# A change to a kernel

A Trainium2 kernel in Tile for eight cores. Each change is traced through the code before it is run; then its result is given, and at the end why.

## The inputs

From the reference program:

~~~python
kernel_name = 'mk_audio_tower_d1_tok_audfeat768_r4_2f3e78'
~~~

The reference program's inputs, by name, type and shape, before any split over the cores:

~~~text
x: bfloat16 [4, 750, 192]
L0_tok_gamma: bfloat16 [192]
L0_tok_beta: bfloat16 [192]
L0_tok_w: bfloat16 [192]
L0_tok_b: bfloat16 [1]
L0_attn_Wq: bfloat16 [192, 192]
L0_attn_Wk: bfloat16 [192, 192]
L0_attn_Wv: bfloat16 [192, 192]
L0_attn_Wproj: bfloat16 [192, 192]
L0_ffn_Wg: bfloat16 [192, 8]
L0_ffn_W1: bfloat16 [8, 192, 768]
L0_ffn_b1: bfloat16 [8, 768]
L0_ffn_W2: bfloat16 [8, 768, 192]
L0_ffn_b2: bfloat16 [8, 192]
~~~

## The kernel

This version passes the check below.

~~~python
import contextlib
import numpy as np
import ml_dtypes
import concourse.bass as bass
import concourse.tile as tile
from concourse import mybir
F32 = mybir.dt.float32
BF = mybir.dt.bfloat16
F16 = mybir.dt.float16
U32 = mybir.dt.uint32
OP = mybir.AluOpType
ACTF = mybir.ActivationFunctionType
NB, N, D, KEEP = 4, 750, 192, 525
PT, NCH = 125, 6
NH, HD = 12, 16
C = 528
Q = 264
E, DF, NM = 8, 768, 6
DG = D + 16
class Half:
    def __init__(self, name, j0, n, T, chunks):
        self.name, self.j0, self.n, self.T, self.TP, self.chunks = name, j0, n, T, n // T, chunks
HA = Half("A", 0, 128, 1, (0, 1))
HB = Half("B", 128, 136, 2, (2, 3, 4))
def input_shard_spec():
    return {"x": (("core_a", "core_b"), None, None)}
def _consts():
    bf = ml_dtypes.bfloat16
    fold = np.zeros((128, 128), np.float32)
    for k in range(128):
        for m in range(128):
            if k // 32 == m // 32 and k % 16 == m % 16:
                fold[k, m] = 1
    i2 = np.concatenate([np.eye(64), np.eye(64)], 0).astype(np.float32)
    perm = np.zeros((192, 384), np.float32)
    for h in range(NH):
        base = (h // 4) * 128 + (h % 4) * 32
        for d in range(HD):
            perm[h * 16 + d, base + d] = 1
            if d % 2 == 0:
                perm[h * 16 + d + 1, base + 16 + d] = -1
            else:
                perm[h * 16 + d - 1, base + 16 + d] = 1
    permk = np.zeros((128, 768), np.float32)
    permk[:96, :384] = perm[:96]
    permk[:96, 384:] = perm[96:]
    io8 = np.tile(np.arange(8, dtype=np.float32)[None], (128, 1))
    cb = np.concatenate([permk, fold, i2, io8], 1).astype(bf)
    tab = np.zeros((8, 128, 592), np.float16)
    cs = np.zeros((8, 128, C), np.float32)
    freq = 1.0 / 10000.0 ** (np.arange(8, dtype=np.float32) / 8)
    for pid in range(8):
        h = pid % 2
        pos = np.arange(C) ^ h
        tab[pid, :, :C] = pos
        tab[pid, :, C:] = pos[:128, None] <= (2 * np.arange(64) + h)[None, :]
        ang = pos[None, :].astype(np.float32) * freq[:, None].astype(np.float32)
        for s in range(4):
            for d in range(16):
                cs[pid, 32 * s + d] = np.cos(ang[d // 2])
                cs[pid, 32 * s + 16 + d] = np.sin(ang[d // 2])
    return cb, tab, cs
def weave(*plan):
    for gen, k in plan:
        i = 0
        while k is None or i < k:
            if next(gen, "end") == "end":
                break
            i += 1
def run(gen):
    for _ in gen:
        pass
def kernel(tc, ins, outs):
    nc = tc.nc
    out = outs[0]
    cb_np, tab_np, cs_np = _consts()
    d_cb = nc.inline_tensor(cb_np, name="cst_bf")
    d_tab = nc.inline_tensor(tab_np, name="cst_tab")
    d_cs = nc.inline_tensor(cs_np, name="cst_cs")
    MM = nc.tensor.matmul
    st = contextlib.ExitStack()
    with st:
        con = st.enter_context(tc.sbuf_pool(name="con", bufs=1))
        wk = st.enter_context(tc.sbuf_pool(name="wk", bufs=1))
        ps = st.enter_context(tc.psum_pool(name="ps", bufs=1))
        def sbank(p, name):
            return ps.tile([p, 512], F32, name=name, tag="s", bufs=4)
        def bank(p, name, tag):
            return ps.tile([p, 512], F32, name=name, tag=tag, bufs=1)
        everyA = con.tile([HA.TP, 8, D], BF, name="everyA")
        everyB = con.tile([HB.TP, 2, 8, D], BF, name="everyB")
        xg = con.tile([PT, NCH, DG], BF, name="xg")
        x = xg[:, :, 0:D]
        xsrc = ins["x"][0].rearrange("(c p) d -> p c d", p=PT)
        nc.sync.dma_start(out=x[:, 0:3, :], in_=xsrc[:, 0:3, :])
        nc.scalar.dma_start(out=x[:, 3:6, :], in_=xsrc[:, 3:6, :])
        gcol = con.tile([96, 2, 2], BF, name="gcol")
        nc.sync.dma_start(out=gcol[:, 0, :], in_=ins["L0_tok_gamma"][:].rearrange("(k p) -> p k", p=96))
        nc.sync.dma_start(out=gcol[:, 1, :], in_=ins["L0_tok_w"][:].rearrange("(k p) -> p k", p=96))
        wgn = con.tile([96, 2, 8], BF, name="wgn")
        nc.sync.dma_start(out=wgn[:], in_=ins["L0_ffn_Wg"][:, :].rearrange("(k p) e -> p k e", p=96))
        pid = nc.sync.partition_id()
        cb = con.tile([128, cb_np.shape[1]], BF, name="cb")
        wqkv = {}
        for nm in ("Wk", "Wq", "Wv", "Wproj"):
            wqkv[nm] = con.tile([96, 2, D], BF, name=nm)
        def wload(nm):
            nc.sync.dma_start(out=wqkv[nm][:], in_=ins["L0_attn_" + nm][:, :].rearrange("(k p) d -> p k d", p=96))
        wload("Wk")
        nc.sync.dma_start(out=cb[:], in_=d_cb[:, :])
        tab = con.tile([128, 592], F16, name="tab")
        nc.sync.dma_start(out=tab[:], in_=d_tab[bass.ds(pid, 1), :, :].rearrange("a p f -> (a p) f"))
        wload("Wq")
        wload("Wv")
        cs = con.tile([128, C], F32, name="cs")
        nc.sync.dma_start(out=cs[:], in_=d_cs[bass.ds(pid, 1), :, :].rearrange("a p f -> (a p) f"))
        wload("Wproj")
        b2s = con.tile([8, D], BF, name="b2s")
        nc.sync.dma_start(out=b2s[:], in_=ins["L0_ffn_b2"][:, :])
        w1a = con.tile([128, E, DF], BF, name="w1a")
        w1b = con.tile([128, E, DF], BF, name="w1b")
        w2 = con.tile([128, E, NM, D], BF, name="w2")
        for g in range(4):
            es = slice(2 * g, 2 * g + 2)
            nc.sync.dma_start(out=w1a[:, es, :], in_=ins["L0_ffn_W1"][es, 0:128, :].rearrange("e p f -> p e f"))
            nc.sync.dma_start(out=w1b[0:64, es, :], in_=ins["L0_ffn_W1"][es, 128:192, :].rearrange("e p f -> p e f"))
            for e in (2 * g, 2 * g + 1):
                nc.sync.dma_start(out=w2[:, e, :, :], in_=ins["L0_ffn_W2"][e].rearrange("(m p) d -> p m d", p=128))
        perm = cb[:96, 0:768].rearrange("p (k f) -> p k f", k=2)
        fold = cb[:, 768:896]
        i2 = cb[:, 896:960]
        iota8 = cb[:, 960:968]
        iota = tab[:PT, 0:C]
        mask = tab[:, C:C + 64]
        ident = con.tile([128, 128], BF, name="ident")
        nc.gpsimd.memset(ident[:], 0.0)
        nc.gpsimd.affine_select(out=ident[:], in_=ident[:], pattern=[[1, 128]], compare_op=OP.not_equal,
                                fill=1.0, base=0, channel_multiplier=-1)
        warm = con.tile([1, 8], F32, name="warm")
        nc.vector.memset(warm[:], 0.0)
        nc.scalar.activation(out=warm[:], in_=warm[:], func=ACTF.Erf)
        dummy = con.tile([128, 512], BF, name="dummy")
        nc.vector.memset(dummy[:], 0.0)
        onesb = con.tile([128, 128], BF, name="onesb")
        nc.vector.memset(onesb[:], 1.0)
        mones = con.tile([PT, 1], BF, name="mones")
        nc.vector.memset(mones[:], -1.0)
        nc.vector.memset(w1b[64:128, 0:4, :], 0.0)
        mhalf = con.tile([128, NCH], F32, name="mhalf")
        nc.vector.memset(mhalf[:], -0.5)
        identf = con.tile([PT, PT], F32, name="identf")
        nc.gpsimd.tensor_copy(out=identf[:], in_=ident[:PT, :PT])
        rbase = con.tile([PT, NCH], F32, name="rbase")
        nc.gpsimd.iota(rbase[:], pattern=[[PT, NCH]], base=0, channel_multiplier=1, allow_small_or_imprecise_dtypes=True)
        vx = con.tile([128, 5, NH, 32], BF, name="vx")
        xn2s = {}
        for H in (HA, HB):
            xn2s[H] = con.tile([H.TP, H.T, 256], BF, name="xn2" + H.name)
        front = tc.manual_schedule(engines={mybir.EngineType.PE, mybir.EngineType.Activation, mybir.EngineType.DVE, mybir.EngineType.Pool})
        front.__enter__()
        pw = bank(128, "pwarm", "z")
        def busy(k):
            for _ in range(k):
                MM(pw[:], lhsT=dummy[:, 0:128], rhs=dummy[:], start=True, stop=True)
        busy(5)
        def heat(p, k, w=512):
            for _ in range(k):
                MM(p[:, 0:w], lhsT=dummy[:, 0:p.shape[0]], rhs=dummy[:, 0:w], start=True, stop=True)
        xt = con.tile([96, 2, N], BF, name="xt")
        gw32 = wk.tile([96, 2], F32, name="gw32")
        gwr = wk.tile([96, 2, 2], BF, name="gwr")
        bst = wk.tile([PT, NCH, 6], F32, name="bst")
        mv = wk.tile([PT, NCH, 2], F32, name="mv")
        for hf in range(2):
            p = [sbank(96, "pxt") for _ in range(2)]
            for c in range(3):
                for io in range(2):
                    MM(p[io][:, PT * c:PT * c + PT], lhsT=x[:, 3 * hf + c, 96 * io:96 * io + 96], rhs=ident[:PT, :PT], start=True, stop=True)
            for io in range(2):
                nc.scalar.copy(out=xt[:, io, 375 * hf:375 * hf + 375], in_=p[io][:, 0:375])
            for c in range(3):
                nc.vector.bn_stats(out=bst[:, 3 * hf + c, :], in_=x[:, 3 * hf + c, :])
            if hf == 0:
                nc.vector.tensor_tensor(out=gw32[:], in0=gcol[:, 0, :], in1=gcol[:, 1, :], op=OP.mult)
                nc.vector.tensor_copy(out=gwr[:, :, 0], in_=gw32[:])
                nc.vector.tensor_tensor(out=gwr[:, :, 1], in0=gw32[:], in1=gwr[:, :, 0], op=OP.subtract)
            busy(2)
        for c in range(NCH):
            nc.vector.bn_aggr(out=mv[:, c, :], in_=bst[:, c, :])
        pd = bank(PT, "pd", "m")
        for c in [NCH] + list(range(NCH)):
            for io in range(2):
                l = xt[:, io, PT * c:PT * c + PT] if c < NCH else onesb[:96, 0:PT]
                MM(pd[:, 2 * c:2 * c + 2], lhsT=l, rhs=gwr[:, io, :], start=(io == 0), stop=(io == 1))
        busy(4)
        ve = wk.tile([PT, NCH], F32, name="ve")
        nc.vector.tensor_scalar(out=ve[:], in0=mv[:, :, 1], scalar1=1e-5, scalar2=None, op0=OP.add)
        rv = wk.tile([PT, NCH], F32, name="rv")
        nc.vector.reciprocal(out=rv[:], in_=ve[:])
        dcp = wk.tile([PT, NCH + 1, 2], F32, name="dcp")
        nc.vector.tensor_copy(out=dcp[:].rearrange("p a b -> p (a b)"), in_=pd[:, 0:14])
        ds = wk.tile([PT, NCH + 1], F32, name="ds")
        nc.vector.tensor_tensor(out=ds[:], in0=dcp[:, :, 0], in1=dcp[:, :, 1], op=OP.add)
        nd = wk.tile([PT, NCH], F32, name="nd")
        nc.vector.scalar_tensor_tensor(out=nd[:], in0=mv[:, :, 0], scalar=ds[:, NCH:NCH + 1], in1=ds[:, 0:NCH], op0=OP.mult, op1=OP.subtract)
        dr = wk.tile([PT, NCH], F32, name="dr")
        nc.vector.scalar_tensor_tensor(out=dr[:], in0=nd[:], scalar=-1.0, in1=rv[:], op0=OP.mult, op1=OP.mult)
        ab = wk.tile([PT, NCH], F32, name="ab")
        nc.vector.scalar_tensor_tensor(out=ab[:], in0=nd[:], scalar=-1.0, in1=nd[:], op0=OP.mult, op1=OP.max)
        key = wk.tile([PT, NCH], F32, name="key")
        nc.vector.tensor_tensor(out=key[:], in0=ab[:], in1=dr[:], op=OP.mult)
        nkey = wk.tile([PT, NCH], F32, name="nkey")
        nc.vector.tensor_scalar(out=nkey[:], in0=key[:], scalar1=-1.0, scalar2=None, op0=OP.mult)
        def split(dst, src):
            nc.vector.tensor_copy(out=dst[:, :, 0:8], in_=src)
            nc.vector.tensor_tensor(out=dst[:, :, 8:16], in0=src, in1=dst[:, :, 0:8], op=OP.subtract)
        pg = bank(96, "pg", "Y")
        for k in range(2):
            MM(pg[:, 0:8], lhsT=onesb[:96, 0:96], rhs=wgn[:, k, :], start=(k == 0), stop=(k == 1))
        wgc = wk.tile([96, 2, 8], F32, name="wgc")
        nc.vector.scalar_tensor_tensor(out=wgc[:], in0=pg[:, 0:8].unsqueeze(1).to_broadcast([96, 2, 8]), scalar=-1.0 / D, in1=wgn[:], op0=OP.mult, op1=OP.add)
        wgh = wk.tile([96, 2, 16], BF, name="wgh")
        split(wgh, wgc[:])
        wpt = con.tile([96, 2, DG], BF, name="wpt")
        rstd = wk.tile([PT, NCH], F32, name="rstd")
        nc.gpsimd.tensor_tensor(out=rstd[:], in0=ve[:], in1=mhalf[:PT, :], op=OP.pow)
        nmr = wk.tile([PT, NCH], F32, name="nmr")
        nc.gpsimd.tensor_tensor(out=nmr[:], in0=mv[:, :, 0], in1=rstd[:], op=OP.mult)
        nc.gpsimd.tensor_scalar(out=nmr[:], in0=nmr[:], scalar1=-1.0, scalar2=None, op0=OP.mult)
        nc.gpsimd.memset(vx[:], 1.0)
        kps = [sbank(PT, "kps") for _ in range(2)]
        kv = [k[:].rearrange("p (c b) -> p c b", b=128)[:, :, 0:PT] for k in kps]
        for c in reversed(range(NCH)):
            MM(kv[c // 4][:, c % 4, :], lhsT=key[:, c:c + 1].to_broadcast([PT, PT]), rhs=identf[:], start=True, stop=True)
        sbc = wk.tile([PT, NCH, PT], F32, name="sbc")
        xn = con.tile([PT, NCH, D], BF, name="xn")
        def norm(c):
            nc.scalar.activation(out=xn[:, c, :], in_=x[:, c, :], func=ACTF.Identity, bias=nmr[:, c:c + 1], scale=rstd[:, c:c + 1])
        norm(0)
        nc.scalar.copy(out=sbc[:, 4:6, :], in_=kv[1][:, 0:2, :])
        norm(1)
        nc.scalar.copy(out=sbc[:, 0:4, :], in_=kv[0])
        G = wk.tile([PT, NCH, NCH, PT], BF, name="G")
        U = wk.tile([PT, NCH, PT], BF, name="U")
        acc = wk.tile([PT, NCH], F32, name="acc")
        for c in reversed(range(NCH)):
            nc.vector.tensor_scalar(out=G[:, c, c:NCH, :], in0=sbc[:, c:NCH, :], scalar1=key[:, c:c + 1], scalar2=0.0,
                                    op0=OP.is_gt, op1=OP.add, accum_out=acc[:, c:c + 1])
        for lo in (3, 0):
            for c in range(lo, lo + 3):
                nc.scalar.activation(out=U[:, c, :], in_=sbc[:, c, :], func=ACTF.Sign, bias=nkey[:, c:c + 1])
            nc.scalar.activation(out=U[:, lo:lo + 3, :], in_=U[:, lo:lo + 3, :], func=ACTF.Square)
            nc.gpsimd.affine_select(out=U[:, lo:lo + 3, :], in_=U[:, lo:lo + 3, :], pattern=[[0, 3], [1, PT]], compare_op=OP.is_gt, fill=0.0, base=0, channel_multiplier=-1)
        for c in range(2, NCH):
            norm(c)
        nc.gpsimd.memset(w1b[64:128, 4:8, :], 0.0)
        nc.sync.dma_start(out=w1b[64:65, :, :], in_=ins["L0_ffn_b1"][:, :].unsqueeze(0))
        for H in (HA, HB):
            nc.gpsimd.memset(xn2s[H][:, :, 192:193], 1.0)
            nc.gpsimd.memset(xn2s[H][:, :, 193:256], 0.0)
        def stack_w(nm):
            w = wqkv[nm]
            p = [sbank(96, "pw") for _ in range(2)]
            o = con.tile([96, 2, 384], BF, name="st" + nm)
            for io in range(2):
                for k in range(2):
                    MM(p[io][:, 0:384], lhsT=w[:, k, 96 * io:96 * io + 96], rhs=perm[:, k, :], start=(k == 0), stop=(k == 1))
                nc.scalar.copy(out=o[:, io, :], in_=p[io][:, 0:384])
            return o
        def transpose_w(nm, o, tag):
            p = bank(96, "pt" + nm, tag)
            for io in range(2):
                for k in range(2):
                    MM(p[:, 192 * io + 96 * k:192 * io + 96 * k + 96], lhsT=wqkv[nm][:, k, 96 * io:96 * io + 96], rhs=ident[:96, :96], start=True, stop=True)
            nc.scalar.copy(out=o, in_=p[:, 0:384].rearrange("p (a b) -> p a b", a=2))
        wks = stack_w("Wk")
        wqs = stack_w("Wq")
        wvt = con.tile([96, 2, D], BF, name="wvt")
        transpose_w("Wv", wvt[:], "h")
        transpose_w("Wproj", wpt[:, :, 0:D], "Y")
        pr = bank(PT, "pr", "m")
        for k in range(2):
            for ko in range(2):
                MM(pr[:96, 32 + 16 * k:48 + 16 * k], lhsT=wqkv["Wproj"][:, ko, 96 * k:96 * k + 96], rhs=wgh[:, ko, :], start=(ko == 0), stop=(ko == 1))
        for c in range(NCH):
            for io in range(2):
                MM(pr[:, 128 + 16 * c:144 + 16 * c], lhsT=xt[:, io, PT * c:PT * c + PT], rhs=wgh[:, io, :], start=(io == 0), stop=(io == 1))
        first = True
        for c in reversed(range(NCH)):
            for c2 in range(c + 1, NCH):
                MM(pr[:, c2:c2 + 1], lhsT=G[:, c, c2, :], rhs=mones[:], start=first, stop=False, skip_group_check=True)
                first = False
            if c == 1:
                busy(1)
                for cc_ in (3, 4, 5, 0, 1, 2):
                    MM(pr[:, cc_:cc_ + 1], lhsT=U[:, cc_, :], rhs=mones[:], start=False, stop=False, skip_group_check=True)
            elif c:
                busy(1 if c > 3 else 2 if c == 2 else 1)
        busy(2)
        rb = wk.tile([PT, NCH], F32, name="rb")
        nc.vector.tensor_tensor(out=rb[:], in0=acc[:], in1=rbase[:], op=OP.add)
        rank = wk.tile([PT, NCH], F32, name="rank")
        nc.vector.tensor_tensor(out=rank[:], in0=pr[:, 0:NCH], in1=rb[:], op=OP.add)
        P = con.tile([PT, NCH, C], BF, name="P")
        for lo, hi in ((0, 256), (256, C)):
            for c in range(NCH):
                nc.vector.tensor_scalar(out=P[:, c, lo:hi], in0=iota[:, lo:hi], scalar1=rank[:, c:c + 1], scalar2=None, op0=OP.is_equal)
        front.__exit__(None, None, None)
        xnt = con.tile([96, 2, C], BF, name="xnt")
        kt = con.tile([128, 3, C], BF, name="kt")
        qt = con.tile([128, 3, Q], BF, name="qt")
        def permute(H):
            c0, nc_ = 2 * H.j0, 2 * H.n
            if H is HA:
                p = [sbank(96, "px") for _ in range(2)]
                for c in range(NCH):
                    for io in range(2):
                        MM(p[io][:, 0:nc_], lhsT=xn[:, c, 96 * io:96 * io + 96], rhs=P[:, c, c0:c0 + nc_], start=(c == 0), stop=(c == NCH - 1))
                nc.scalar.copy(out=xnt[:, 0, c0:c0 + nc_], in_=p[0][:, 0:nc_])
                nc.scalar.copy(out=xnt[:, 1, c0:c0 + nc_], in_=p[1][:, 0:nc_])
                heat(bank(128, "heat", "z"), 2)
                return
            p = [bank(96, "px", "m"), bank(96, "px", "h")]
            for io in range(2):
                for c in range(NCH):
                    MM(p[io][:, 0:nc_], lhsT=xn[:, c, 96 * io:96 * io + 96], rhs=P[:, c, c0:c0 + nc_], start=(c == 0), stop=(c == NCH - 1))
                    if c == 2:
                        yield
                nc.scalar.copy(out=xnt[:, io, c0:c0 + nc_], in_=p[io][:, 0:nc_])
                yield
        def qkv(H):
            c0, nc_, n = 2 * H.j0, 2 * H.n, H.n
            p = sbank(128, "pqa") if H is HA else bank(128, "pqa", "z")
            for j in range(3):
                for io in range(2):
                    MM(p[:, n * j:n * j + n], lhsT=wqs[:, io, 128 * j:128 * j + 128], rhs=xnt[:, io, c0:c0 + nc_:2], start=(io == 0), stop=(io == 1))
            qa = wk.tile([128, 3, n], BF, name="qa", tag="qa", bufs=2)
            nc.vector.tensor_tensor(out=qa[:], in0=p[:, 0:3 * n].rearrange("p (a b) -> p a b", a=3),
                                    in1=cs[:, c0:c0 + nc_:2].unsqueeze(1).to_broadcast([128, 3, n]), op=OP.mult)
            yield
            for j in range(3):
                p = bank(128, "pk", "m") if H is HB and j == 0 else sbank(128, "pk")
                for io in range(2):
                    MM(p[:, 0:nc_], lhsT=wks[:, io, 128 * j:128 * j + 128], rhs=xnt[:, io, c0:c0 + nc_], start=(io == 0), stop=(io == 1))
                nc.vector.tensor_tensor(out=kt[:, j, c0:c0 + nc_], in0=p[:, 0:nc_], in1=cs[:, c0:c0 + nc_], op=OP.mult)
            yield
            pf = bank(128, "pq", "z")
            MM(pf[:, 0:3 * n], lhsT=fold, rhs=qa[:].rearrange("p a b -> p (a b)"), start=True, stop=True)
            nc.scalar.copy(out=qt[:, :, H.j0:H.j0 + n], in_=pf[:, 0:3 * n].rearrange("p (a b) -> p a b", a=3))
            yield
            pv = bank(128, "pvv", "Y") if H is HA else sbank(128, "pvv")
            for i, c in enumerate(H.chunks[:2]):
                for io in range(2):
                    MM(pv[:, D * i:D * i + D], lhsT=xnt[:, io, 128 * c:128 * c + 128], rhs=wvt[:, io, :], start=(io == 0), stop=(io == 1))
            for i, c in enumerate(H.chunks[:2]):
                nc.scalar.copy(out=vx[:, c, :, 0:16], in_=pv[:, D * i:D * i + D].rearrange("p (h d) -> p h d", h=NH))
            if len(H.chunks) > 2:
                pv = bank(128, "pv4", "z")
                for io in range(2):
                    MM(pv[0:16, 0:D], lhsT=xnt[:, io, 512:528], rhs=wvt[:, io, :], start=(io == 0), stop=(io == 1))
                nc.scalar.copy(out=vx[0:16, 4, :, 0:16], in_=pv[0:16, 0:D].rearrange("p (h d) -> p h d", h=NH))
            yield
        def router_terms():
            wpg = wk.tile([96, 2, 8], F32, name="wpg")
            nc.vector.reduce_sum(out=wpg[:], in_=pr[:96, 32:64].rearrange("p (k s e) -> p k e s", k=2, s=2), axis=mybir.AxisListType.X)
            split(wpt[:, :, D:DG], wpg[:])
            xwg = wk.tile([PT, NCH, 8], F32, name="xwg")
            nc.vector.reduce_sum(out=xwg[:], in_=pr[:, 128:224].rearrange("p (k s e) -> p k e s", k=NCH, s=2), axis=mybir.AxisListType.X)
            split(xg[:, :, D:DG], xwg[:])
        def behind(inst, first):
            tc.add_manual_dep(inst.ins, first.ins.name, mybir.DependencyInfo(mybir.DependencyClass.NoSync, mybir.DependencyReason.DATA), reason="order")
        def attention(H, S):
            n = H.n
            last = H.chunks[-1]
            todo = [(c, sp) for c in range(last + 1) for sp in range(2)]
            def geo(c):
                q0 = max(H.j0, 64 * c)
                return q0, H.j0 + n - q0, (128 if c < 4 else 16)
            def weights(c, sp):
                q0, m, nk = geo(c)
                p = [sbank(128, "psc") for _ in range(2)]
                for j in range(3):
                    for s in range(2):
                        r = 32 * (2 * sp + s)
                        MM(p[s][:nk, j * m:j * m + m], lhsT=kt[r:r + 32, j, 128 * c:128 * c + nk], rhs=qt[r:r + 32, j, q0:q0 + m], start=True, stop=True)
                w32s = []
                for s in range(2):
                    w32 = wk.tile([128, 3, m], F32, name="w32", tag="w32", bufs=6)
                    nc.scalar.activation(out=w32[:nk].rearrange("p a b -> p (a b)"), in_=p[s][:nk, 0:3 * m], func=ACTF.Erf, scale=0.25)
                    w32s.append(w32)
                return c, w32s
            def finish(c, w32s):
                q0, m, nk = geo(c)
                ws = []
                dg = min(64, m) if 64 * c >= H.j0 else 0
                for w32 in w32s:
                    w = wk.tile([128, 3, m], BF, name="w", tag="w", bufs=12)
                    if m > dg:
                        eng = nc.gpsimd if H is HA else nc.vector
                        i = eng.tensor_scalar(out=w[:nk, :, dg:m], in0=w32[:nk, :, dg:m], scalar1=1.0, scalar2=None, op0=OP.add)
                        if "after" in S and H is HB:
                            behind(i, S["after"])
                    if dg:
                        i = nc.vector.scalar_tensor_tensor(out=w[:nk, :, 0:dg], in0=w32[:nk, :, 0:dg], scalar=1.0,
                                                           in1=mask[:nk, 0:dg].unsqueeze(1).to_broadcast([nk, 3, dg]), op0=OP.add, op1=OP.mult)
                        if "after" in S:
                            behind(i, S["after"])
                    ws.append(w)
                return ws
            def av(c, ws):
                if "Y" not in S:
                    S["Y"] = bank(128, "Y", "Y")
                Y = S["Y"]
                q0, m, nk = geo(c)
                for j in range(3):
                    for sl in range(4):
                        MM(Y[32 * sl:32 * sl + 32, j * n + q0 - H.j0:j * n + n], lhsT=vx[:nk, c, 4 * j + sl, :], rhs=ws[sl][:nk, j, :],
                           start=(c == 0 and j == 0), stop=(c == last), tile_position=(0, 32 * sl), skip_group_check=True)
            held = []
            kept = []
            def score(keep=False):
                if todo:
                    kept.append(weights(*todo.pop(0)))
                    if not keep:
                        late()
            def late():
                while kept:
                    held.append(finish(*kept.pop(0)))
            done = []
            def mix():
                if len(held) >= 2:
                    av(len(done), held.pop(0) + held.pop(0))
                    done.append(1)
            return score, mix, late
        def chain_begin(H, S):
            T, TP = H.T, H.TP
            h = bank(TP, "hps", "h")
            S["h"] = h
            for t in range(T):
                for c in range(NCH):
                    a = 2 * (H.j0 + t)
                    MM(h[:, DG * t:DG * t + DG], lhsT=P[:, c, a:a + 2 * T * (TP - 1) + 1:2 * T], rhs=xg[:, c, :],
                       start=(t == 0 and c == 0), stop=False, skip_group_check=True)
                yield
        def chain(H, S, heats):
            T, TP, n, nm = H.T, H.TP, H.n, H.name
            Y = S["Y"]
            ysb = wk.tile([128, 3, n], BF, name="ysb" + nm)
            nc.scalar.copy(out=ysb[:].rearrange("p a b -> p (a b)"), in_=Y[:, 0:3 * n])
            yield
            pt = [bank(TP, "pty", "m" if t == 0 else "Y") for t in range(T)]
            heat(pt[0], heats[0])
            for t in range(T):
                for j in range(3):
                    MM(pt[t][:, 128 * j:128 * j + 128], lhsT=ysb[:, j, t::T], rhs=ident[:], start=True, stop=True)
            den = wk.tile([TP, T, NH], F32, name="den" + nm)
            pv = [pt[t][:, 0:384].rearrange("p (h x) -> p h x", x=32) for t in range(T)]
            for t in range(T):
                nc.vector.tensor_scalar(out=den[:, t, :], in0=pv[t][:, :, 16], scalar1=1e-6, scalar2=None, op0=OP.max)
            rec = wk.tile([TP, T, NH], F32, name="rec" + nm)
            nc.vector.reciprocal(out=rec[:], in_=den[:])
            yn = wk.tile([TP, T, D], BF, name="yn" + nm)
            for t in range(T):
                nc.vector.tensor_tensor(out=yn[:, t, :].rearrange("p (h d) -> p h d", h=NH), in0=pv[t][:, :, 0:16],
                                        in1=rec[:, t, :].unsqueeze(2).to_broadcast([TP, NH, 16]), op=OP.mult)
            yield
            p = bank(96, "pyt", "z" if H is HA else "m")
            heat(p, heats[1])
            for k in range(2):
                for t in range(T):
                    o = n * k + TP * t
                    MM(p[:, o:o + TP], lhsT=yn[:, t, 96 * k:96 * k + 96], rhs=ident[:TP, :TP], start=True, stop=True)
            yt = wk.tile([96, 2, n], BF, name="yt" + nm)
            nc.scalar.copy(out=yt[:].rearrange("p a b -> p (a b)"), in_=p[:, 0:2 * n])
            yield
            h = S["h"]
            for t in range(T):
                for k in range(2):
                    MM(h[:, DG * t:DG * t + DG], lhsT=yt[:, k, TP * t:TP * t + TP], rhs=wpt[:, k, :], start=False, stop=(k == 1), skip_group_check=True)
            bs = wk.tile([TP, T, 6], F32, name="bs" + nm)
            mv2 = wk.tile([TP, T, 2], F32, name="mv2" + nm)
            for t in range(T):
                nc.vector.bn_stats(out=bs[:, t, :], in_=h[:, DG * t:DG * t + D])
            for t in range(T):
                nc.vector.bn_aggr(out=mv2[:, t, :], in_=bs[:, t, :])
            ve2 = wk.tile([TP, T], F32, name="ve2" + nm)
            nc.vector.tensor_scalar(out=ve2[:], in0=mv2[:, :, 1], scalar1=1e-5, scalar2=None, op0=OP.add)
            rs2 = wk.tile([TP, T], F32, name="rs2" + nm)
            nc.gpsimd.tensor_tensor(out=rs2[:], in0=ve2[:], in1=mhalf[:TP, 0:T], op=OP.pow)
            hv = h[:, 0:DG * T].rearrange("p (t c) -> p t c", t=T)
            lg = wk.tile([TP, T, 8], F32, name="lg" + nm)
            nc.vector.reduce_sum(out=lg[:], in_=hv[:, :, D:DG].rearrange("p t (s e) -> p t e s", s=2), axis=mybir.AxisListType.X)
            hsb = con.tile([TP, T, D], F32, name="hsb" + nm)
            S["hsb"] = hsb
            nc.scalar.copy(out=hsb[:], in_=hv[:, :, 0:D])
            m8 = wk.tile([TP, T, 8], F32, name="m8" + nm)
            ix = wk.tile([TP, T, 8], U32, name="ix" + nm)
            for t in range(T):
                nc.vector.max(out=m8[:, t, :], in_=lg[:, t, :])
            for t in range(T):
                nc.vector.max_index(out=ix[:, t, :], in_max=m8[:, t, :], in_values=lg[:, t, :])
            df = wk.tile([TP, T], F32, name="df" + nm)
            nc.vector.tensor_tensor(out=df[:], in0=m8[:, :, 0], in1=m8[:, :, 1], op=OP.subtract)
            ixf = wk.tile([TP, T, 2], F32, name="ixf" + nm)
            nc.vector.tensor_copy(out=ixf[:], in_=ix[:, :, 0:2])
            eq = wk.tile([TP, T, 2, 8], F32, name="eq" + nm)
            nc.vector.tensor_tensor(out=eq[:], in0=ixf[:].unsqueeze(3).to_broadcast([TP, T, 2, 8]),
                                    in1=iota8[:TP, :].unsqueeze(1).unsqueeze(1).to_broadcast([TP, T, 2, 8]), op=OP.is_equal)
            dz = wk.tile([TP, T], F32, name="dz" + nm)
            idz = nc.vector.tensor_tensor(out=dz[:], in0=df[:], in1=rs2[:], op=OP.mult)
            sg = wk.tile([TP, 2, T], F32, name="sg" + nm)
            nc.scalar.activation(out=sg[:, 0, :], in_=dz[:], func=ACTF.Sigmoid)
            nc.scalar.activation(out=sg[:, 1, :], in_=dz[:], func=ACTF.Sigmoid, scale=-1.0)
            xn2 = xn2s[H]
            for t in range(T):
                ixn = nc.vector.tensor_scalar(out=xn2[:, t, 0:192], in0=hsb[:, t, :], scalar1=mv2[:, t, 0:1], scalar2=rs2[:, t:t + 1], op0=OP.subtract, op1=OP.mult)
                behind(ixn, idz)
            cwa = wk.tile([TP, T, 2, 8], F32, name="cwa" + nm)
            cw = wk.tile([TP, T, 8], BF, name="cw" + nm)
            nc.vector.tensor_tensor(out=cwa[:], in0=eq[:], in1=sg[:].rearrange("p i t -> p t i").unsqueeze(3).to_broadcast([TP, T, 2, 8]), op=OP.mult)
            nc.vector.tensor_tensor(out=cw[:], in0=cwa[:, :, 0, :], in1=cwa[:, :, 1, :], op=OP.add)
            yield
            dg = con.tile([TP, T, E, TP], BF, name="dg" + nm)
            xe = con.tile([128, E, 2, n], BF, name="xe" + nm)
            S["xe"] = xe
            for e0 in range(0, E, 2):
                eng = nc.vector if e0 == 0 else nc.gpsimd
                i = eng.tensor_tensor(out=dg[:, :, e0:e0 + 2, :], in0=cw[:, :, e0:e0 + 2].unsqueeze(3).to_broadcast([TP, T, 2, TP]),
                                  in1=ident[:TP, :TP].unsqueeze(1).unsqueeze(1).to_broadcast([TP, T, 2, TP]), op=OP.mult)
                if e0 == 0:
                    S["dg"] = i
            for e in range(E):
                p = bank(128, "pe", "m") if e % 2 == 0 else sbank(128, "pe") if H is HA else bank(128, "pe", "Y")
                for i in range(2):
                    for t in range(T):
                        o = n * i + TP * t
                        MM(p[:, o:o + TP], lhsT=xn2[:, t, 128 * i:128 * i + 128], rhs=dg[:, t, e, :], start=True, stop=True)
                o = xe[:, e].rearrange("p a b -> p (a b)")
                if e % 2 == 0:
                    nc.scalar.copy(out=o, in_=p[:, 0:2 * n])
                else:
                    nc.vector.tensor_copy(out=o, in_=p[:, 0:2 * n])
                if e == 1:
                    p = bank(8, "pct", "m" if H is HA else "Y")
                    for t in range(T):
                        MM(p[:, TP * t:TP * t + TP], lhsT=cw[:, t, :], rhs=ident[:TP, :TP], start=True, stop=True)
                    cwt = con.tile([8, n], BF, name="cwt" + nm)
                    S["cwt"] = cwt
                    nc.vector.tensor_copy(out=cwt[:], in_=p[:, 0:n])
                if e % 2 == 1:
                    yield
        def moe(H, S):
            T, TP, n, nm = H.T, H.TP, H.n, H.name
            xe, hsb = S["xe"], S["hsb"]
            hT = {}
            def up(e):
                p = [sbank(128, "hp") for _ in range(2)]
                h = wk.tile([128, NM, n], BF, name="hT", tag="hT", bufs=3)
                for m in range(NM):
                    for k in range(2):
                        for c in range(2):
                            w = (w1a if k == 0 else w1b)[:, e, 128 * m + 64 * c:128 * m + 64 * c + 64]
                            r = xe[:, e, k, :]
                            MM(p[m // 3][64 * c:64 * c + 64, n * (m % 3):n * (m % 3) + n], lhsT=w, rhs=r, start=(m % 3 == 0 and k == 0), stop=(k == 1),
                               tile_position=(0, 64 * c), skip_group_check=True)
                    if m % 2 == 1 and m < 5:
                        yield
                nc.scalar.activation(out=h[:, 0:3, :].rearrange("p a b -> p (a b)"), in_=p[0][:, 0:3 * n], func=ACTF.Relu)
                if H is HA and e > 2:
                    nc.scalar.activation(out=h[:, 3:6, :].rearrange("p a b -> p (a b)"), in_=p[1][:, 0:3 * n], func=ACTF.Relu)
                else:
                    nc.vector.tensor_scalar(out=h[:, 3:6, :].rearrange("p a b -> p (a b)"), in0=p[1][:, 0:3 * n], scalar1=0.0, scalar2=None, op0=OP.max)
                hT[e] = h
            def down(e):
                h = hT[e]
                if e == 0:
                    S["z"] = bank(128, "z", "z")
                z = S["z"]
                for g in range(0, NM, 2):
                    for m, d in ((g, 0), (g, 1), (g + 1, 0), (g + 1, 1), (g, 2), (g + 1, 2)):
                        o = 64 * (d if d < 2 else m % 2)
                        zz = z[o:o + 64, 0:n] if d < 2 else z[o:o + 64, n:2 * n]
                        MM(zz, lhsT=w2[:, e, m, 64 * d:64 * d + 64], rhs=h[:, m, :], start=(e == 0 and m == 0 and d < 2), stop=False,
                           tile_position=(0, o), skip_group_check=True)
                    if g < 4:
                        yield
            yield from up(0)
            yield
            for e in range(1, E):
                yield from up(e)
                yield
                yield from down(e - 1)
                yield
            yield from down(E - 1)
            z = S["z"]
            for d in range(3):
                o = 64 * (d % 2)
                zz = z[o:o + 64, 0:n] if d < 2 else z[o:o + 64, n:2 * n]
                MM(zz, lhsT=b2s[:, 64 * d:64 * d + 64], rhs=S["cwt"][:], start=False, stop=True, tile_position=(0, o), skip_group_check=True)
            yield "z"
            zs = wk.tile([128, 2, n], BF, name="zs" + nm)
            nc.scalar.copy(out=zs[:, 0, :], in_=z[:, 0:n])
            nc.vector.tensor_copy(out=zs[:, 1, :], in_=z[:, n:2 * n])
            fin = con.tile([TP, T, D], BF, name="fin" + nm)
            p = bank(TP, "pf", "m")
            for t in range(T):
                MM(p[:, D * t:D * t + 128], lhsT=zs[:, 0, TP * t:TP * t + TP], rhs=ident[:], start=True, stop=True)
                MM(p[:, D * t + 128:D * t + 192], lhsT=zs[:, 1, TP * t:TP * t + TP], rhs=i2, start=True, stop=True)
            nc.vector.tensor_tensor(out=fin[:].rearrange("p a b -> p (a b)"), in0=p[:, 0:D * T], in1=hsb[:].rearrange("p a b -> p (a b)"), op=OP.add)
            S["fin"] = fin
            yield
        with tc.collective(replica_groups=[list(range(8))], shared_outs=[everyA[:], everyB[:]], sems=2) as cc:
            SA, SB = {}, {}
            middle = tc.manual_schedule(engines={mybir.EngineType.PE})
            middle.__enter__()
            run(permute(HA))
            pB, qA, qB = permute(HB), qkv(HA), qkv(HB)
            warmer = []
            def newheat(tag):
                warmer.append(bank(128, "heat", tag))
            def onheat():
                heat(warmer[-1], 1)
            def latew():
                SB["after"] = SA["dg"]
                late()
                del SB["after"]
            def go(*gens):
                for g in gens:
                    if callable(g):
                        g()
                    else:
                        next(g, None)
            PA, VA, _ = attention(HA, SA)
            PB, VB, late = attention(HB, SB)
            cA, cB = chain(HA, SA, (0, 0, 0, 0)), chain(HB, SB, (0, 0, 0, 0))
            mA = moe(HA, SA)
            router_terms()
            hA, hB = chain_begin(HA, SA), chain_begin(HB, SB)
            steps = {"a": cA, "b": cB, "p": pB, "t": qA, "q": qB, "S": PA, "W": VA, "P": PB, "V": VB, "M": mA, "g": hA, "h": hB, "n": lambda: newheat("m"), "N": lambda: newheat("Y"), "K": lambda: PB(True), "w": latew, "d": onheat}
            for one in ("ttpptppStSqSgSWWaqaqNddPPaddPaddPVqhKhnddaVKwMMMVPaPMMMVaPPMMMaVMMM"
                        "bMbMMMbMMMbMMMMMMMMMMMMMMMMbMbMMMbMMMb"):
                with tc.high_priority(200) if one in "abW" else contextlib.nullcontext():
                    go(steps[one])
            run(cA)
            run(cB)
            while next(mA) != "z":
                pass
            mb = moe(HB, SB)
            for _ in range(3):
                next(mb)
            run(mA)
            inc = cc.remote_dma_broadcast_einops(everyA[:], SA["fin"][:, 0, :], remote_sem=cc.sems[0], repeat="R p f -> S p R f")
            for _ in range(11):
                next(mb)
            cc.wait_inc(cc.sems[0], inc, acquire=[everyA[:]])
            nc.sync.dma_start(out=out[:, 0:256, :].rearrange("b (p h) d -> p b (h d)", h=2), in_=everyA[:].rearrange("p (b h) d -> p b (h d)", h=2))
            run(mb)
            inc = 0
            for t in range(2):
                inc += cc.remote_dma_broadcast_einops(everyB[:, t], SB["fin"][:, t, :], remote_sem=cc.sems[1], repeat="R p f -> S p R f")
            middle.__exit__(None, None, None)
            cc.wait_inc(cc.sems[1], inc, acquire=[everyB[:]])
        for t in range(2):
            eng = nc.sync if t == 0 else nc.scalar
            eng.dma_start(out=out[:, 256:524, :].rearrange("b (p t h) d -> t p b (h d)", t=2, h=2)[t], in_=everyB[0:67, t].rearrange("p (b h) d -> p b (h d)", h=2))
        nc.sync.dma_start(out=out[:, 524, :].unsqueeze(0), in_=everyB[67:68, 0, 0:8:2, :])
~~~

## The check

Each version is built for the chip and then run in the instruction-level simulator with its race detector on. The run must end, and the outputs must be finite and agree with the reference within bounds. A version can fail by a data race, a semaphore race, a deadlock, NaN or inf, wrong values, a read of memory that it has not written, or a refusal by the build. The simulator fills memory that was never written with NaN and refuses most reads of bytes that still belong to an earlier tile. Tile gives a tile its slot at its first write; tiles of one tag take their slots in the order in which the code first writes them, while other ready work may be reordered; a deadlock over slots is found when the kernel is built. The race detector takes semaphore waits and drains, with what follows from them, as order. Queue order serves between TensorE's matmuls and transposes, except in the row-tile case below; on another engine it does not order a compute instruction's write after an earlier compute instruction's read, whatever the distance. It also counts as data races, when nothing orders them, two engines on one PSUM bank and 32-partition quadrant, reads included; two matmuls from different row tiles of one tiling mode into one bank and quadrant; and two Pool instructions in which different Q7 cores both read or both write the same 16 partitions, the cores being counted from each operand's start partition. A wait on an engine's compute instruction covers its earlier compute instructions. Most reads of SBUF or PSUM bytes last written under another tensor's name are refused, padding included.

## Change 1, to the kernel above

~~~diff
--- before.py
+++ after.py
@@ -348,14 +348,14 @@
             MM(pf[:, 0:3 * n], lhsT=fold, rhs=qa[:].rearrange("p a b -> p (a b)"), start=True, stop=True)
             nc.scalar.copy(out=qt[:, :, H.j0:H.j0 + n], in_=pf[:, 0:3 * n].rearrange("p (a b) -> p a b", a=3))
             yield
-            pv = bank(128, "pvv", "Y") if H is HA else sbank(128, "pvv")
+            pv = bank(128, "pvv", "Y" if H is HA else "z")
             for i, c in enumerate(H.chunks[:2]):
                 for io in range(2):
                     MM(pv[:, D * i:D * i + D], lhsT=xnt[:, io, 128 * c:128 * c + 128], rhs=wvt[:, io, :], start=(io == 0), stop=(io == 1))
             for i, c in enumerate(H.chunks[:2]):
                 nc.scalar.copy(out=vx[:, c, :, 0:16], in_=pv[:, D * i:D * i + D].rearrange("p (h d) -> p h d", h=NH))
             if len(H.chunks) > 2:
-                pv = bank(128, "pv4", "z")
+                pv = bank(128, "pv4", "m")
                 for io in range(2):
                     MM(pv[0:16, 0:D], lhsT=xnt[:, io, 512:528], rhs=wvt[:, io, :], start=(io == 0), stop=(io == 1))
                 nc.scalar.copy(out=vx[0:16, 4, :, 0:16], in_=pv[0:16, 0:D].rearrange("p (h d) -> p h d", h=NH))
@@ -637,7 +637,7 @@
             router_terms()
             hA, hB = chain_begin(HA, SA), chain_begin(HB, SB)
             steps = {"a": cA, "b": cB, "p": pB, "t": qA, "q": qB, "S": PA, "W": VA, "P": PB, "V": VB, "M": mA, "g": hA, "h": hB, "n": lambda: newheat("m"), "N": lambda: newheat("Y"), "K": lambda: PB(True), "w": latew, "d": onheat}
-            for one in ("ttpptppStSqSgSWWaqaqNddPPaddPaddPVqhKhnddaVKwMMMVPaPMMMVaPPMMMaVMMM"
+            for one in ("ttpptppStSqSgSWWaqaqNddPPaddPaPVKqhKaVwMMMhPVaPMMMVaPPMMMaVMMM"
                         "bMbMMMbMMMbMMMMMMMMMMMMMMMMbMbMMMbMMMb"):
                 with tc.high_priority(200) if one in "abW" else contextlib.nullcontext():
                     go(steps[one])
~~~

### Trace

1. The diff, in order.
 - Hunk 1a: HB's `pvv` moves from tag "s" (4 banks) to tag "z" (1 bank). HA's stays on "Y".
 - Hunk 1b: `pv4`, 16 partitions by 192 columns, moves from "z" to "m".
 - Hunk 2: the step string drops `n` and four `d`, puts both `K` before the fifth `a`, and delays the second `h` until after the first `MMM`.

2. Step counts. After `WW` the new tail is `aqaqNddPPaddPaPVKqhKaVwMMMhPVaPMMMVaPPMMMaVMMM`. `a` occurs 2+1+1+1+1+1+1 = 8 times, as before. HB scores are four `P`, two `K`, then four `P`: 10, which equals `todo` (5 chunks by 2). `V` occurs five times, for chunks 0 to 4. `h` occurs twice, one for each t of HB. `q` occurs four times, and `M` still comes in four groups of three. No stage is lost.

3. Does each `V` find its two held entries? `mix` does nothing silently when `len(held) >= 2` fails.
 - PP, P, P fill held with c0, c0, c1, c1. First `V` takes c0.
 - K and K keep c2 sp0 and sp1 in `kept`. Second `V` takes c1, then `w` moves c2 into held.
 - `P` adds c3 sp0, and the third `V` takes the c2 pair. The next `P` completes c3 for the fourth `V`.
 - PP gives c4 for the fifth. All five run before the first `b`, so `Y = S["Y"]` is complete.

4. Does `latew` find `SA["dg"]`? The yields of `chain` place ysb at a1, yn at a2, yt at a3, cw at a4, and dg with e=0,1 at a5. Five `a` precede `w`, so `S["dg"] = i` has run. That instruction and HB's `finish` are both on VectorE, and dg needs only cw and ident. No cycle arises from `behind`.

5. Tag "z": `pqa` of HB, `pq` of HB, `pyt` of HA (a3), then the new `pvv`, then `S["z"]` in down(0). `pyt`'s reader is the yt copy, which needs only earlier matmuls. `pvv` is read by two scalar copies into vx, with no need of later PE work. down(0) is the third `MMM`, well after the fourth `q`. The order closes.

6. Tag "m": `px` and `pk` of HB, `pty` of HA (a2), the new `pv4` (fourth q), then `pe` e=0 and `pct` in a5. `pty` is read by den and yn, both issued in a2. `pv4`'s copy reads `pv[0:16, 0:D]`, exactly the bytes written. The heat tile that formerly stood here had no reader; `warmer[-1]` is now always the Y tile from `N`.

7. Tag "Y": can a `d` write the heat tile after HB's Y takes the slot? All four `d` lie before the first `V`, where `bank(128, "Y", "Y")` is first written. None follows, so no stale heat write exists.

8. Accumulation in `pvv`: columns 0..191 finish io=0,1 before the second chunk's `start=True`. The Trainium skill says that flag clears bits and not data over the bank, so the finished sum survives. 384 columns fit the 512 of one bank. `pv4` stands alone in its bank.

9. Tag "h": HB's `hps` opens at the first `h`, after a4, whose bn_stats, lg and hsb copy are the last reads of HA's tile. The second `h` adds t=1 with `start=False` on columns whose bits t=0's first matmul cleared, so it overwrites; nothing else enters that bank between. chain HB needs it only at its fourth `b`.

10. Could "w32" (6) or "w" (12) lock? K2's two w32 take the slots of the third `P`, whose finish has no `after`. The next P takes the fourth's, and the one after takes K1's, freed by `w`. For w, K1 and K2 write numbers 17 to 20, reusing HA numbers 5 to 8, released by `WW`; 21 and 22 reuse the pair freed at the first `V`. Every "s" reader therefore depends only on earlier PE work, so removing one "s" tile merely shifts slots.

11. Data before use: K1 comes before the fourth `q` but reads kt and qt from the second and third. vx chunks 2 to 4 are written by the fourth `q`, and the first reader is the third `V`. up(0) and up(1) read xe 0 and 1 from a5; up(2), in the last `MMM`, reads e=2 from a6.

12. Weighing: every tag chain runs forward in PE order, and all generator counts match. The riskiest new access is `pv4` in "m" between `pty` and `pe`; it is closed by its scalar copy, which depends only on preceding matmuls and frees the slot before a5. No fault was found, so the forecast is a pass.

Verdict before the run: it passes the check (chance of passing: 90 in 100).

### Result

The version passed the check.

## Why change 1 passed

A near version deadlocked:

~~~text
concourse.bass_interp.DeadlockException: Deadlock detected!
Tile Y_742 (needed by I-743, InstMatmult from kernel.py::417) is waiting for a slot of tag 'Y' (without tag= or offset=, a tile's tag is its name) of pool 'ps' (bufs=1); all of that tag's slots are held by heat_634.
If the tiles on a line above must be live at the same time, raise bufs= for their tag or give some of them another tag.
Core 0, ins I-744, InstMatmult from kernel.py::417 deadlocked waiting for instruction I-743, InstMatmult from kernel.py::417 to start in instruction I-744
[cut]
~~~

From that version to this one:

~~~diff
--- before.py
+++ after.py
@@ -638,5 +638,5 @@
             hA, hB = chain_begin(HA, SA), chain_begin(HB, SB)
             steps = {"a": cA, "b": cB, "p": pB, "t": qA, "q": qB, "S": PA, "W": VA, "P": PB, "V": VB, "M": mA, "g": hA, "h": hB, "n": lambda: newheat("m"), "N": lambda: newheat("Y"), "K": lambda: PB(True), "w": latew, "d": onheat}
-            for one in ("ttpptppStSqSgSWWaqaqNddPPaddPaPVKqhKdaVwMMMhPVaPMMMVaPPMMMaVMMM"
+            for one in ("ttpptppStSqSgSWWaqaqNddPPaddPaPVKqhKaVwMMMhPVaPMMMVaPPMMMaVMMM"
                         "bMbMMMbMMMbMMMMMMMMMMMMMMMMbMbMMMbMMMb"):
                 with tc.high_priority(200) if one in "abW" else contextlib.nullcontext():
~~~

The place nearest to breaking is tag "Y", which has one bank. `newheat("Y")` at `N` makes a heat tile that `onheat` (`d`) writes through `warmer[-1]`. HB's attention accumulator takes the same tag at the first `V`, by `S["Y"] = bank(128, "Y", "Y")`. PE runs under `tc.manual_schedule`, so its matmuls keep code order, and a tile gives up its slot only after its last access. The rule, from the message and Tile's slot accounting: no access to the old tile may come after the new tile's first write on that in-order queue.

In the passing string, all four `d` stand before the first `V` (`NddPPaddPaPV`), so the heat tile is finished when Y asks for the slot. The near version differs only in `KqhKdaVw` against `KqhKaVw`. Its fifth `d` comes after the first `V` and still writes the Y-tag heat tile. Y_742's first matmul (I-743) therefore waits for a slot held by heat_634, whose last write stands behind it on PE. The build reports the deadlock, and no program results.

The kernel before the change also had `d` after `V`, but its `n` first ran `newheat("m")`, so those writes went to tag "m".

The trace in hindsight. The forecast was right. Step 7 decided it: "All four `d` lie before the first `V`" is the condition that the near version breaks. One slip, in step 2: "`q` occurs four times" follows the tail after `WW`, which holds three; the fourth stands before `WW`, so the whole string has four and the conclusion stands. The other counts hold on recounting: eight `a`, ten HB scores, five `V`, and the w and w32 slot reuse of step 10. The pass settles steps 5, 6 and 10 for the checker: moving `pvv` to "z" and `pv4` to "m" locks no slot. It shows nothing about a run on the chip. No step rested on left-out lines.

To carry over. When a string of schedule steps is reordered, find for each single-bank tag the last write of the old tile, unread warm-up matmuls included, and check that it precedes the next tile's first write on the manually ordered engine. Where a helper writes `warmer[-1]`, recheck which tile that is once a step that appends to the list is dropped.
